# A change to a kernel

A Trainium2 kernel in Tile for eight cores. Each change is traced through the code before it is run; then its result is given, and at the end why.

## The inputs

From the reference program:

~~~python
kernel_name = 'mk_cond_resid_d2_seqx_r2_6880ef'
~~~

The reference program's inputs, by name, type and shape, before any split over the cores:

~~~text
x: bfloat16 [2, 2048, 512]
cond_1024: bfloat16 [2, 512]
L0_cond_W1: bfloat16 [512, 512]
L0_cond_b1: bfloat16 [512]
L0_cond_W2: bfloat16 [512, 512]
L0_cond_b2: bfloat16 [512]
L1_cond_W_z: bfloat16 [512, 512]
L1_cond_U_z: bfloat16 [512, 512]
L1_cond_C_z: bfloat16 [512, 512]
L1_cond_b_z: bfloat16 [512]
L1_cond_W_r: bfloat16 [512, 512]
L1_cond_U_r: bfloat16 [512, 512]
L1_cond_C_r: bfloat16 [512, 512]
L1_cond_b_r: bfloat16 [512]
L1_cond_W: bfloat16 [512, 512]
L1_cond_U: bfloat16 [512, 512]
L1_cond_C: bfloat16 [512, 512]
L1_cond_b: bfloat16 [512]
~~~

## The kernel

This version passes the check below.

~~~python
from concourse import mybir, bass
from concourse.libnrt import PhysicalAddress, get_dma_mask_from_physical, logical_to_physical_core_id
from concourse.masks import make_identity
AF = mybir.ActivationFunctionType
ALU = mybir.AluOpType
F32 = mybir.dt.float32
F16 = mybir.dt.float16
B16 = mybir.dt.bfloat16
GROUPS = [list(range(8))]
NSWEEP = 8
L = 4
def input_shard_spec():
    return {}
def _to_rank0(arm):
    rank = arm.logical % 8
    dst = logical_to_physical_core_id(arm.logical - rank, arm.node_id_4)
    mask = get_dma_mask_from_physical(arm.pa.phys, dst)
    return rank, PhysicalAddress.from_phys(dst, node_id=arm.node_id_4), mask
def kernel(tc, ins, outs):
    nc = tc.nc
    out = outs[0]
    pid = nc.partition_id()
    with tc.sbuf_pool(name="const", bufs=1) as cp, tc.sbuf_pool(name="work", bufs=3) as wp, tc.psum_pool(
        name="ps", bufs=1
    ) as pp:
        def bank(i, shape, dt=F32):
            return pp.tile(shape, dt, name=f"bank{i}", tag=f"b{i}")
        E_ = mybir.EngineType
        cond = cp.tile([2, 512], B16, name="cond")
        braw = cp.tile([20, 128], B16, name="braw")
        w1 = cp.tile([128, 4, 512], B16, name="w1")
        w2 = cp.tile([128, 4, 512], B16, name="w2")
        xs = cp.tile([128, 4, 512], B16, name="xs")
        bias_names = ["L0_cond_b1", "L0_cond_b2", "L1_cond_b_r", "L1_cond_b", "L1_cond_b_z"]
        W, U, CC, P, vme, v2 = {}, {}, {}, {}, {}, {}
        suffix = {"r": "_r", "h": "", "z": "_z"}
        for g in ("z", "h", "r"):
            W[g] = cp.tile([128, 4, 512], B16, name=f"W{g}")
            CC[g] = cp.tile([128, 4, 512], B16, name=f"C{g}")
            U[g] = cp.tile([128, 4, 512], B16, name=f"U{g}")
            P[g] = cp.tile([128, 4, 2, 4, 64], B16, name=f"P{g}")
        idx = (pid % 2) * 4 + pid // 2
        xv = ins["x"].rearrange("b (q p j) f -> (b q) p (j f)", q=4, p=128)
        with tc.manual_schedule(engines={E_.SP}):
            nc.sync.dma_start(out=cond[:], in_=ins["cond_1024"][:, :])
            def bias(i):
                nc.sync.dma_start(out=braw[4 * i : 4 * i + 4, :], in_=ins[bias_names[i]].rearrange("(m p) -> m p", p=128))
            for i, (t, nm) in enumerate(((w1, "L0_cond_W1"), (w2, "L0_cond_W2"))):
                tv = ins[nm].rearrange("(o p) i -> p o i", p=128)
                for lo in (0, 2):
                    nc.sync.dma_start(out=t[:, lo : lo + 2, :], in_=tv[:, lo : lo + 2, :])
                    bias(2 * i + lo // 2)
            bias(4)
            nc.sync.dma_start(out=xs[:].rearrange("p j f -> p (j f)"), in_=xv[bass.ds(idx, 1), :, :].rearrange("a p f -> (a p) f"))
            for t, nm in ((W, "W_z"), (CC, "C_z"), (W, "W"), (CC, "C"), (W, "W_r"), (CC, "C_r"), (U, "U_r"), (U, "U_z"), (U, "U")):
                g = {"z": "z", "r": "r"}.get(nm[-1], "h") if "_" in nm else "h"
                nc.sync.dma_start(out=t[g][:], in_=ins[f"L1_cond_{nm}"].rearrange("(k p) m -> p k m", p=128))
        warm = cp.tile([128, 1], F32, name="warm")
        ident = cp.tile([128, 128], B16, name="ident")
        AxT = cp.tile([128, 2, 4, 66], F16, name="AxT")
        BxT = cp.tile([128, 2, 4, 66], F16, name="BxT")
        Ax = [AxT[:, s] for s in range(2)]
        Bx = [BxT[:, s] for s in range(2)]
        carr = [cp.tile([128, 10, 4], F16, name=f"carr{k}") for k in range(NSWEEP - 2)]
        csend = [cp.tile([128, 4], F16, name=f"csend{k}") for k in range(NSWEEP - 2)]
        bsel = pid % 2
        ops = []
        def at(t, fn, *args):
            ops.append((t, len(ops), fn, args))
        def emit_ops():
            with tc.manual_schedule(engines={E_.PE, E_.Activation, E_.DVE, E_.Pool}):
                for _, _, fn, args in sorted(ops, key=lambda o: o[:2]):
                    fn(*args)
            ops.clear()
        def small(nm, dt=F32, shape=(128, 4, 2)):
            return cp.tile(list(shape), dt, name=nm)
        cT, bT = small("cT", B16), small("bT", F32, (128, 5, 4))
        hpre, hsg, h1 = small("hpre"), small("hsg"), small("h1", B16)
        gpre, gate2, gme = small("gpre"), small("gate2"), small("gme", F32, (128, 4))
        nvz = small("nvz", F32, (128, 4))
        w1T = cp.tile([128, 4, 512], B16, name="w1T")
        w2T = cp.tile([128, 4, 512], B16, name="w2T")
        pst = {}
        def start_dmas():
            make_identity(nc, ident[:])
            nc.gpsimd.memset(AxT[:], 0.0)
            nc.gpsimd.memset(BxT[:], 0.0)
            for t in carr:
                nc.gpsimd.memset(t[:, 0:2, :], 0.0)
            nc.vector.memset(warm[:], 0.0)
            nc.scalar.activation(warm[:], warm[:], AF.Sigmoid)
        def pe_warm(n):
            p_ = bank(7, [128, 128])
            for i in range(n):
                nc.tensor.matmul(p_[:], ident[:], ident[:], start=True, stop=True)
        def pe_cond():
            ps = pst["cond"] = bank(6, [128, 512], B16)
            for k in range(4):
                nc.tensor.transpose(ps[:, 2 * k : 2 * k + 2], cond[:, k * 128 : (k + 1) * 128], ident[:2, :2])
        def pe_bias():
            nc.tensor.transpose(pst["cond"][:, 8:28], braw[:], ident[:20, :20])
        def dve_cond():
            nc.vector.tensor_copy(cT[:].rearrange("p a b -> p (a b)"), pst["cond"][:, 0:8])
        def dve_bias():
            ps = pst["cond"]
            nc.vector.tensor_copy(bT[:].rearrange("p a b -> p (a b)"), ps[:, 8:28])
        def pe_tr(w, o, bi):
            p_ = pst["tr"] = bank(bi, [128, 512], B16)
            for i in range(4):
                nc.tensor.transpose(p_[:, i * 128 : (i + 1) * 128], w[:, o, i * 128 : (i + 1) * 128], ident[:])
        def ev_tr(wt_, o):
            dst = wt_[:, :, o * 128 : (o + 1) * 128]
            src = pst["tr"][:].rearrange("p (i c) -> p i c", i=4)
            if o % 2:
                nc.scalar.copy(dst, src)
            else:
                nc.vector.tensor_copy(dst, src)
        def small_mm(wt_, rhs, key, bi, ms=range(4)):
            if 0 in ms:
                pst[key] = bank(bi, [128, 8])
            p_ = pst[key]
            for m in ms:
                for k in range(4):
                    nc.tensor.matmul(p_[:, 2 * m : 2 * m + 2], wt_[:, k, m * 128 : (m + 1) * 128], rhs[:, k, :], start=(k == 0), stop=(k == 3))
        def biased(o, key, row):
            nc.vector.tensor_tensor(o[:], pst[key][:].rearrange("p (m b) -> p m b", b=2), bT[:, row, :].unsqueeze(2).to_broadcast([128, 4, 2]), op=ALU.add)
        def gate_h():
            biased(hpre, "h", 0)
            nc.scalar.activation(hsg[:], hpre[:], AF.Sigmoid)
            nc.vector.tensor_mul(h1[:], hsg[:], hpre[:])
        def gate_g():
            biased(gpre, "g", 1)
            nc.scalar.activation(gate2[:], gpre[:], AF.Sigmoid)
            nc.vector.tensor_scalar_add(gate2[:], gate2[:], 2.0)
            nc.vector.tensor_copy(gme[:].unsqueeze(2), gate2[:, :, bass.ds(bsel, 1)])
        x1t = cp.tile([128, 4, 512], F32, name="x1t")
        gbc = cp.tile([128, 512], F32, name="gbc")
        identf = cp.tile([128, 128], F32, name="identf")
        x1b = cp.tile([128, 4, 512], B16, name="x1b")
        def pe_x(m):
            p_ = pst["x", m] = bank((4, 5, 0, 1)[m], [128, 512], B16)
            for j in range(4):
                nc.tensor.transpose(p_[:, j * 128 : (j + 1) * 128], xs[:, j, m * 128 : (m + 1) * 128], ident[:])
        def ev_x1b(m):
            if m % 2:
                nc.scalar.activation(x1b[:, m, :], pst["x", m][:], AF.Copy, scale=gme[:, m : m + 1])
            else:
                nc.vector.tensor_scalar(x1b[:, m, :], pst["x", m][:], gme[:, m : m + 1], None, op0=ALU.mult)
        def pe_gbc():
            p_ = pst["gbc"] = bank(6, [128, 512])
            for m in range(4):
                nc.tensor.transpose(p_[:, m * 128 : (m + 1) * 128], gme[:, m : m + 1].to_broadcast([128, 128]), identf[:])
        def act_gbc():
            nc.scalar.copy(gbc[:], pst["gbc"][:])
        def pool_x1t(j, h):
            sl = slice(h * 256, (h + 1) * 256)
            nc.gpsimd.tensor_mul(x1t[:, j, sl], xs[:, j, sl], gbc[:, sl])
        izc = cp.tile([128, 4, 512], F16, name="izc")
        ihh = cp.tile([128, 4, 512], F16, name="ihh")
        def v_of(g):
            v2[g], vme[g] = small(f"v2{g}"), small(f"vme{g}", F32, (128, 4))
            biased(v2[g], g, {"r": 2, "h": 3, "z": 4}[g])
            nc.vector.tensor_copy(vme[g][:].unsqueeze(2), v2[g][:, :, bass.ds(bsel, 1)])
            if g == "z":
                nc.vector.tensor_scalar_mul(nvz[:], vme[g][:], -1.0)
        def pe_p(g, m, bi):
            p_ = pst[g, m] = bank(bi, [128, 512])
            for k in range(4):
                nc.tensor.matmul(p_[:], W[g][:, k, m * 128 : (m + 1) * 128], x1b[:, k, :], start=(k == 0), stop=(k == 3))
        def ev_p(g, m, vec):
            dst = P[g][:, :, :, m, :]
            src = pst[g, m][:].rearrange("p (j s c) -> p j s c", j=4, s=2)
            if vec:
                nc.vector.tensor_scalar(dst, src, vme[g][:, m : m + 1], None, op0=ALU.add)
            else:
                nc.scalar.activation(dst, src, AF.Identity, bias=vme[g][:, m : m + 1])
        def act_iz(m):
            nc.scalar.activation(izc[:, m, :], pst["z", m][:], AF.Sigmoid, scale=-1.0, bias=nvz[:, m : m + 1])
        def act_ih(m):
            nc.scalar.activation(ihh[:, m, :], pst["h", m][:], AF.Tanh, bias=vme["h"][:, m : m + 1])
        def pool_ia(m):
            a2 = wp.tile([128, 2, 128], F16, name="ia")
            zv = izc[:, m, :].rearrange("p (a e t) -> p a e t", a=2, e=2)
            nc.gpsimd.tensor_mul(a2[:], zv[:, :, 0, :], zv[:, :, 1, :])
            nc.gpsimd.tensor_mul(
                AxT[:, :, m, 2:66],
                a2[:, 0].rearrange("p (s c) -> p s c", s=2),
                a2[:, 1].rearrange("p (s c) -> p s c", s=2),
            )
        iq = [cp.tile([128, 512], F16, name=f"iq{m}") for m in range(4)]
        def dve_uq(m):
            u_ = wp.tile([128, 512], F16, name="iu")
            nc.vector.tensor_mul(u_[:], izc[:, m, :], ihh[:, m, :])
            nc.vector.tensor_sub(iq[m][:], ihh[:, m, :], u_[:])
        def dve_rec(ms):
            t1, q_ = {}, iq
            prev = {m: iq[m][:, 0:128] for m in ms}
            for j in range(1, 4):
                for m in ms:
                    t1[m] = wp.tile([128, 128], F16, name="it")
                    nc.vector.tensor_mul(t1[m][:], izc[:, m, j * 128 : (j + 1) * 128], prev[m])
                for m in ms:
                    if j < 3:
                        t2 = wp.tile([128, 128], F16, name="iv")
                        nc.vector.tensor_add(t2[:], t1[m][:], q_[m][:, j * 128 : (j + 1) * 128])
                        prev[m] = t2[:]
                    else:
                        nc.vector.tensor_add(
                            BxT[:, :, m, 2:66],
                            t1[m][:].rearrange("p (s c) -> p s c", s=2),
                            q_[m][:, j * 128 :].rearrange("p (s c) -> p s c", s=2),
                        )
        S = [[cp.tile([128, 266], F16, name=f"S{s}{i}") for i in range(2)] for s in range(2)]
        def starts(s, i):
            return S[s][i][:, 0:264].rearrange("p (m c) -> p m c", m=4)[:, :, 2:66]
        def ends(s, i):
            return S[s][i][:, 2:266].rearrange("p (m c) -> p m c", m=4)[:, :, 64:65]
        every = cp.tile([128, 8, 4, 512], B16, name="every")
        hfin = cp.tile([128, 4, 4, 128], F16, name="hfin")
        identh = cp.tile([128, 128], F16, name="identh")
        yt = cp.tile([128, 4, 512], B16, name="yt")
        NCAR = len(carr)
        carry_inc = {}
        with tc.collective(
            replica_groups=GROUPS, shared_outs=[t[:, 2:10, :] for t in carr], sems=NCAR
        ) as cc:
            def send_carry(sw, nxt):
                if sw < NCAR:
                    nc.gpsimd.tensor_copy(csend[sw][:].unsqueeze(2), ends(1, nxt))
                    inc = cc.remote_dma_broadcast_einops(carr[sw][:, 2:10, :], csend[sw][:], remote_sem=cc.sems[sw], repeat="R p f -> S p R f")
                    carry_inc[sw] = inc
            def wait_carry(sw):
                cc.wait_inc(cc.sems[sw], carry_inc[sw], acquire=[carr[sw][:, 2:10, :]])
            def scan(s, h, nxt):
                lo, hi = HALF[h]
                f = lambda t: t[:, lo:hi].rearrange("p m c -> p (m c)")
                nc.vector.tensor_tensor_scan(S[s][nxt][:, 1 + lo * 66 : 1 + hi * 66], f(Ax[s]), f(Bx[s]), 0.0, op0=ALU.mult, op1=ALU.add)
                if s == 0:
                    nc.gpsimd.tensor_copy(Bx[1][:, lo:hi, 1:2], ends(0, nxt)[:, lo:hi])
            HALF = ((0, 2), (2, 4))
            at(-0.9, start_dmas)
            at(0.0, pe_warm, 14)
            at(2.3, pe_cond)
            at(2.6, dve_cond)
            at(4.6, pe_bias)
            at(4.75, dve_bias)
            for o in range(4):
                at(2.5 + 0.4 * o, pe_tr, w1, o, o % 4)
                at(2.8 + 0.4 * o, ev_tr, w1T, o)
                at(3.4 + 0.4 * o, small_mm, w1T, cT, "h", 7, (o,))
                at(4.21 + 0.4 * o, pe_tr, w2, o, o % 4)
                at(4.51 + 0.4 * o, ev_tr, w2T, o)
                at(6.4 + 0.1 * o, small_mm, w2T, h1, "g", 7, (o,))
            at(5.0, gate_h)
            at(6.9, gate_g)
            at(0.0, nc.scalar.copy, identh[:], ident[:])
            at(0.0, nc.scalar.copy, identf[:], ident[:])
            at(8.0, pe_gbc)
            at(9.5, act_gbc)
            for m in range(4):
                at(6.85 + 0.25 * m, pe_x, m)
                at(7.3 + 0.25 * m, ev_x1b, m)
            for gi, g in enumerate(("z", "h", "r")):
                t0 = 8.6 + gi * 4.4
                tv = (10.2, 13.2, 15.0)[gi]
                at(tv, small_mm, CC[g], cT, g, 6)
                at(tv + 0.1, v_of, g)
                for m in range(4):
                    e = t0 + 1.05 * (m + 1)
                    at(e - 1.0, pe_p, g, m, (2, 3, 7, 4, 5, 0, 1)[(gi * 4 + m) % 7])
                    if g == "z":
                        at(max(e, t0 + 2.2) + 0.1 + 0.1 * m, act_iz, m)
                        at(max(e, t0 + 2.2) + 0.2 + 0.1 * m, ev_p, g, m, True)
                        at(max(e, t0 + 2.2) + 0.8 + 0.1 * m, pool_ia, m)
                    elif g == "h":
                        at(e + 0.2, act_ih, m)
                        at(e + 0.8, ev_p, g, m, False)
                        at(e + 1.0, dve_uq, m)
                        if m % 2:
                            at(e + 1.6, dve_rec, (m - 1, m))
                            for s in range(2):
                                at(e + 1.61 + 2.2 * s * (m == 1) + 0.01 * s, scan, s, m // 2, 1)
                    else:
                        at(e + 0.2, ev_p, g, m, False)
            at(99.0, send_carry, 0, 1)
            emit_ops()
            def mm(p_, g, rhs, with_p):
                if with_p is not None:
                    nc.tensor.matmul(p_[:].rearrange("p m c -> p (m c)"), ident[:], with_p.rearrange("p m c -> p (m c)"), start=True, stop=False)
                for m in range(4):
                    for k in range(4):
                        nc.tensor.matmul(
                            p_[:, m, :], U[g][:, k, m * 128 : (m + 1) * 128], rhs[:, k, :],
                            start=(with_p is None and k == 0), stop=(k == 3 and (m == 3 or with_p is None)),
                        )
            def wt(nm, dt=F16):
                return wp.tile([128, 4, 64], dt, name=nm)
            def pe_piece(j):
                p_ = pst["y"] = bank(6 + j % 2, [128, 512], F16)
                for m in range(4):
                    nc.tensor.transpose(p_[:, m * 128 : (m + 1) * 128], hfin[:, j, m, :], identh[:])
            def dve_piece(j):
                nc.vector.tensor_add(yt[:, j, :], pst["y"][:], x1t[:, j, :])
            def send_piece(j):
                for arm in tc.SwitchCoreId([E_.Pool], n=128):
                    rank, pa, mask = _to_rank0(arm)
                    if rank == 0:
                        if j == 0:
                            co.wait_entry_barrier(synchronizes=[every[:]])
                        else:
                            total = 0
                            for src in range(1, 8):
                                phys = logical_to_physical_core_id(arm.logical + src, arm.node_id_4)
                                total += bin(get_dma_mask_from_physical(phys, arm.pa.phys)).count("1")
                            co.wait_inc(co.sems[j - 1], total, acquire=[every[:, 1:8, j - 1, :]])
                    elif j < 4:
                        co.remote_dma(
                            every[:, rank, j, :], yt[:, j, :], remote_sem=co.sems[j],
                            pid=pa.pnc, routing_id=pa.rid, dma_engine_mask=mask,
                        )
            T = 3.7
            offs = ((0.0, 0.66, 1.72), (1.19, 2.38, 3.04))
            st = [starts(s, 1) for s in range(2)]
            A = [None, None]
            tl = [{}, {}]
            def mm_half(s, g, rhs, j, add=True):
                ps_ = [bank(2 * s + h, [128, 2, 64]) for h in range(2)]
                for h, (lo, hi) in enumerate(HALF if add else ()):
                    nc.tensor.matmul(ps_[h][:].rearrange("p m c -> p (m c)"), ident[:], P[g][:, j, s, lo:hi].rearrange("p m c -> p (m c)"), start=True, stop=False)
                for k0, k1 in HALF:
                    for h, (lo, hi) in enumerate(HALF):
                        for m in range(lo, hi):
                            for k in range(k0, k1):
                                nc.tensor.matmul(ps_[h][:, m - lo, :], U[g][:, k, m * 128 : (m + 1) * 128], rhs[:, k, :], start=(not add and k == 0 and m == lo), stop=(k == 3 and m == hi - 1))
                return ps_
            def pe_r(s, j):
                tl[s]["pr"] = mm_half(s, "r", st[s], j, s == 0)
                tl[s]["r"], tl[s]["rp"] = wt(f"r{s}"), wt(f"rp{s}")
                if s == 1:
                    tl[s]["ra"] = wt(f"ra{s}", F32)
            def dve_ra(s, h, j):
                lo, hi = HALF[h]
                nc.vector.tensor_add(tl[s]["ra"][:, lo:hi], tl[s]["pr"][h][:], P["r"][:, j, s, lo:hi])
            def act_r(s, h):
                lo, hi = HALF[h]
                nc.scalar.activation(tl[s]["r"][:, lo:hi], tl[s]["ra"][:, lo:hi] if s else tl[s]["pr"][h][:], AF.Sigmoid)
            def dve_r(s, h):
                lo, hi = HALF[h]
                nc.vector.tensor_mul(tl[s]["rp"][:, lo:hi], tl[s]["r"][:, lo:hi], st[s][:, lo:hi])
            def pe_z(s, j):
                pz = tl[s]["pz"] = bank(4 + s, [128, 4, 64])
                mm(pz, "z", st[s], P["z"][:, j, s] if s else None)
                tl[s]["zc"] = wt(f"zc{s}")
                tl[s]["za"] = pz if s else wt(f"za{s}", F32)
            def dve_za(s, j):
                nc.vector.tensor_add(tl[s]["za"][:], tl[s]["pz"][:], P["z"][:, j, s])
            def act_zc(s):
                nc.scalar.activation(tl[s]["zc"][:], tl[s]["za"][:], AF.Sigmoid, scale=-1.0)
            def pool_a(s, j):
                zc = tl[s]["zc"]
                if j == 0:
                    A[s] = zc[:]
                elif j == 3:
                    nc.gpsimd.tensor_mul(Ax[s][:, :, 2:66], A[s], zc[:])
                else:
                    An = wt(f"A{s}")
                    nc.gpsimd.tensor_mul(An[:], A[s], zc[:])
                    A[s] = An[:]
            def pool_ap(s, cur):
                tl[s]["ap"] = wt(f"ap{s}")
                nc.gpsimd.tensor_mul(tl[s]["ap"][:], A[s], starts(s, cur))
            def pool_w(s):
                tl[s]["w"] = wt(f"w{s}")
                nc.gpsimd.tensor_sub(tl[s]["w"][:], st[s], tl[s]["ap"][:])
            def pe_h(s, j):
                tl[s]["ph"] = mm_half(s, "h", tl[s]["rp"], j)
                tl[s].update(hh=wt(f"hh{s}"), d=wt(f"d{s}"), zd=wt(f"zd{s}"))
            def act_h(s, h):
                lo, hi = HALF[h]
                nc.scalar.activation(tl[s]["hh"][:, lo:hi], tl[s]["ph"][h][:], AF.Tanh)
            def dve_d(s, h, off):
                lo, hi = HALF[h]
                src = tl[s]["w"] if off else st[s]
                nc.vector.tensor_sub(tl[s]["d"][:, lo:hi], src[:, lo:hi], tl[s]["hh"][:, lo:hi])
            def dve_zd(s, h):
                lo, hi = HALF[h]
                nc.vector.tensor_mul(tl[s]["zd"][:, lo:hi], tl[s]["zc"][:, lo:hi], tl[s]["d"][:, lo:hi])
            def dve_pn(s, h, j, last):
                lo, hi = HALF[h]
                if h == 0:
                    tl[s]["pn"] = hfin[:, j, :, s * 64 : (s + 1) * 64] if last else wt(f"pn{s}")[:]
                nc.vector.tensor_add(tl[s]["pn"][:, lo:hi], tl[s]["hh"][:, lo:hi], tl[s]["zd"][:, lo:hi])
                if h == 1:
                    st[s] = tl[s]["pn"]
            def pool_carry(sw):
                wait_carry(sw - 1)
                nc.gpsimd.tensor_copy(
                    Bx[0][:, :, 1:2].rearrange("p m o -> p (m o)"),
                    carr[sw - 1][:, bass.ds(pid, 1), :].rearrange("p o m -> p (o m)"),
                )
            def dve_b(s, h):
                lo, hi = HALF[h]
                nc.vector.tensor_add(Bx[s][:, lo:hi, 2:66], tl[s]["hh"][:, lo:hi], tl[s]["zd"][:, lo:hi])
            def dve_scan(s, h, nxt):
                lo, hi = HALF[h]
                f = lambda t: t[:, lo:hi].rearrange("p m c -> p (m c)")
                nc.vector.tensor_tensor_scan(S[s][nxt][:, 1 + lo * 66 : 1 + hi * 66], f(Ax[s]), f(Bx[s]), 0.0, op0=ALU.mult, op1=ALU.add)
                if s == 0:
                    nc.gpsimd.tensor_copy(Bx[1][:, lo:hi, 1:2], ends(0, nxt)[:, lo:hi])
                if h == 1:
                    st[s] = starts(s, nxt)
            for i in range(8):
                at(0.6 + i // 4 * (4 * T + 0.5) + 0.7 * (i % 4), pool_x1t, i // 2, i % 2)
            def plan(sw):
                last = sw == NSWEEP - 1
                cur, nxt = sw % 2, (sw + 1) % 2
                for j in range(L):
                    base = ((sw - 1) * L + j) * T + (sw - 1) * 0.5
                    end = j == L - 1 and not last
                    for s in range(2):
                        tr, tz, th = (base + o for o in offs[s])
                        at(tr, pe_r, s, j)
                        at(tz, pe_z, s, j)
                        at(th, pe_h, s, j)
                        ra = 0.0 if s == 0 else 0.38
                        for h in range(2):
                            if s == 1:
                                at(tr + 0.60 + 0.19 * h, dve_ra, s, h, j)
                            at(tr + 0.73 + ra + 0.16 * h, act_r, s, h)
                            at(tr + 1.10 + ra + 0.14 * h, dve_r, s, h)
                            at(th + 0.73 + 0.16 * h, act_h, s, h)
                            at(th + 1.02 + 0.14 * h, dve_d, s, h, end)
                            at(th + 1.30 + 0.14 * h, dve_zd, s, h)
                        za = tz + (0.73 if s == 0 else 0.40)
                        if s == 0:
                            at(za, dve_za, s, j)
                        at(za + 0.47, act_zc, s)
                        if not last:
                            at(za + 0.80, pool_a, s, j)
                            if j == L - 2:
                                at(za + 0.81, pool_ap, s, cur)
                            if j == L - 1:
                                at(tr + 0.01, pool_w, s)
                        for h in range(2):
                            if end:
                                at(th + 1.58 + 0.14 * h, dve_b, s, h)
                                at(th + 1.73 + 0.2 * h, dve_scan, s, h, nxt)
                            else:
                                at(th + 1.58 + 0.14 * h, dve_pn, s, h, j, last)
                        if end:
                            if s == 0:
                                at(base + 0.9, pool_carry, sw)
                            else:
                                at(th + 2.0, send_carry, sw, nxt)
                    if last:
                        at(base + T + 1.7, pe_piece, j)
                        at(base + T + 2.2, dve_piece, j)
                        at(base + T + 2.9, send_piece, j)
                        if j == L - 1:
                            at(base + T + 3.0, send_piece, L)
            for sw in range(1, NSWEEP - 1):
                plan(sw)
            emit_ops()
        with tc.collective(replica_groups=GROUPS, shared_outs=[every[:]], sems=4) as co:
            plan(NSWEEP - 1)
            emit_ops()
        ov = out.rearrange("b (q p j) f -> b q p j f", q=4, p=128)
        for arm in tc.SwitchCoreId([E_.SP], n=128):
            if arm.logical % 8:
                continue
            for j in range(4):
                nc.sync.dma_start(out=ov[0, 0, :, j, :], in_=yt[:, j, :])
                ev = every[:, :, j, :].rearrange("p (q b) f -> p q b f", b=2)
                nc.sync.dma_start(out=ov[0, 1:4, :, j, :].rearrange("q p f -> p q f"), in_=ev[:, 1:4, 0, :])
                nc.sync.dma_start(out=ov[1, :, :, j, :].rearrange("q p f -> p q f"), in_=ev[:, :, 1, :])
~~~

## The check

Each version is built for the chip and then run in the instruction-level simulator with its race detector on. The run must end, and the outputs must be finite and agree with the reference within bounds. A version can fail by a data race, a semaphore race, a deadlock, NaN or inf, wrong values, a read of memory that it has not written, or a refusal by the build. The simulator fills memory that was never written with NaN and refuses most reads of bytes that still belong to an earlier tile. Tile gives a tile its slot at its first write; tiles of one tag take their slots in the order in which the code first writes them, while other ready work may be reordered; a deadlock over slots is found when the kernel is built.

## Change 1, to the kernel above

~~~diff
--- before.py
+++ after.py
@@ -9,6 +9,7 @@
 GROUPS = [list(range(8))]
 NSWEEP = 8
 L = 4
+TOL = 2.0**-6
 def input_shard_spec():
     return {}
 def _to_rank0(arm):
@@ -61,8 +62,8 @@
         BxT = cp.tile([128, 2, 4, 66], F16, name="BxT")
         Ax = [AxT[:, s] for s in range(2)]
         Bx = [BxT[:, s] for s in range(2)]
-        carr = [cp.tile([128, 10, 4], F16, name=f"carr{k}") for k in range(NSWEEP - 2)]
-        csend = [cp.tile([128, 4], F16, name=f"csend{k}") for k in range(NSWEEP - 2)]
+        carr = [cp.tile([128, 10, 4], F16, name=f"carr{k}") for k in range(NSWEEP - 1)]
+        csend = [cp.tile([128, 4], F16, name=f"csend{k}") for k in range(NSWEEP - 1)]
         bsel = pid % 2
         ops = []
         def at(t, fn, *args):
@@ -216,6 +217,10 @@
         def ends(s, i):
             return S[s][i][:, 2:266].rearrange("p (m c) -> p m c", m=4)[:, :, 64:65]
         every = cp.tile([128, 8, 4, 512], B16, name="every")
+        cnt = cp.tile([128, 4], F16, name="cnt")
+        chk = cp.tile([128, 8, 4], F16, name="chk")
+        ones = cp.tile([128, 1], F16, name="ones")
+        flag = cp.tile([1, 1], mybir.dt.int32, name="flag")
         hfin = cp.tile([128, 4, 4, 128], F16, name="hfin")
         identh = cp.tile([128, 128], F16, name="identh")
         yt = cp.tile([128, 4, 512], B16, name="yt")
@@ -239,6 +244,8 @@
                     nc.gpsimd.tensor_copy(Bx[1][:, lo:hi, 1:2], ends(0, nxt)[:, lo:hi])
             HALF = ((0, 2), (2, 4))
             at(-0.9, start_dmas)
+            at(0.0, nc.gpsimd.memset, cnt[:], 0.0)
+            at(0.0, nc.gpsimd.memset, ones[:], 1.0)
             at(0.0, pe_warm, 14)
             at(2.3, pe_cond)
             at(2.6, dve_cond)
@@ -306,7 +313,7 @@
                     rank, pa, mask = _to_rank0(arm)
                     if rank == 0:
                         if j == 0:
-                            co.wait_entry_barrier(synchronizes=[every[:]])
+                            co.wait_entry_barrier(synchronizes=[every[:], chk[:]])
                         else:
                             total = 0
                             for src in range(1, 8):
@@ -411,6 +418,32 @@
                     st[s] = starts(s, nxt)
             for i in range(8):
                 at(0.6 + i // 4 * (4 * T + 0.5) + 0.7 * (i % 4), pool_x1t, i // 2, i % 2)
+            def accepted(eng, col, a, b, shape):
+                d, q, e = (wp.tile(shape, F16, name=f"ck{col}{i}") for i in range(3))
+                eng.tensor_sub(d[:], a, b)
+                eng.tensor_mul(q[:], d[:], d[:])
+                eng.tensor_scalar(e[:], q[:], TOL * TOL, None, op0=ALU.is_le)
+                with nc.allow_low_precision("counts up to 256 are exact in fp16"):
+                    nc.vector.tensor_reduce(
+                        cnt[:, col : col + 1], e[:], axis=mybir.AxisListType.XY if len(shape) == 3 else mybir.AxisListType.X, op=ALU.add
+                    )
+            def check_stream(s, cur):
+                nxt_start = S[s][cur][:, 2:266].rearrange("p (m c) -> p m c", m=4)[:, :, 1:65]
+                accepted(nc.vector, s, hfin[:, 3, :, s * 64 : (s + 1) * 64], nxt_start, [128, 4, 64])
+            def check_carry(cur):
+                got = carr[NSWEEP - 2][:, bass.ds(pid, 1), :].rearrange("p o m -> p (o m)")
+                accepted(nc.gpsimd, 2, got, starts(0, cur)[:, :, 0:1].rearrange("p m o -> p (m o)"), [128, 4])
+            def send_check():
+                inc = co.remote_dma_broadcast_einops(chk[:], cnt[:], remote_sem=co.sems[4], repeat="R p f -> S p R f")
+                co.wait_inc(co.sems[4], inc, acquire=[chk[:]])
+            def verdict():
+                tot = wp.tile([128, 1], F32, name="tot")
+                bad = wp.tile([128, 1], F16, name="bad")
+                nc.vector.tensor_reduce(tot[:], chk[:], axis=mybir.AxisListType.XY, op=ALU.add)
+                nc.vector.tensor_scalar(bad[:], tot[:], 8 * (2 * 256 + 4) - 0.5, None, op0=ALU.is_lt)
+                p_ = bank(0, [128, 1])
+                nc.tensor.matmul(p_[0:1, :], bad[:], ones[:], start=True, stop=True)
+                nc.vector.tensor_copy(flag[:], p_[0:1, :])
             def plan(sw):
                 last = sw == NSWEEP - 1
                 cur, nxt = sw % 2, (sw + 1) % 2
@@ -457,11 +490,17 @@
                         at(base + T + 2.2, dve_piece, j)
                         at(base + T + 2.9, send_piece, j)
                         if j == L - 1:
-                            at(base + T + 3.0, send_piece, L)
+                            at(base + 1.0, check_carry, cur)
+                            at(base + T + 1.69, check_stream, 0, cur)
+                            at(base + T + 1.71, check_stream, 1, cur)
+                            at(base + T + 3.0, send_check)
+                            at(base + T + 3.1, send_piece, L)
+                            at(base + T + 6.0, verdict)
             for sw in range(1, NSWEEP - 1):
                 plan(sw)
+            at((NSWEEP - 2) * (L * T + 0.5) + 3.0, wait_carry, NSWEEP - 2)
             emit_ops()
-        with tc.collective(replica_groups=GROUPS, shared_outs=[every[:]], sems=4) as co:
+        with tc.collective(replica_groups=GROUPS, shared_outs=[every[:], chk[:]], sems=5) as co:
             plan(NSWEEP - 1)
             emit_ops()
         ov = out.rearrange("b (q p j) f -> b q p j f", q=4, p=128)
@@ -473,3 +512,58 @@
                 ev = every[:, :, j, :].rearrange("p (q b) f -> p q b f", b=2)
                 nc.sync.dma_start(out=ov[0, 1:4, :, j, :].rearrange("q p f -> p q f"), in_=ev[:, 1:4, 0, :])
                 nc.sync.dma_start(out=ov[1, :, :, j, :].rearrange("q p f -> p q f"), in_=ev[:, :, 1, :])
+        fail = nc.values_load(flag[0:1, 0:1], min_val=0, max_val=128)
+        xblk = ins["x"].rearrange("b (n p) f -> (b n) p f", p=128)
+        oblk = out.rearrange("b (n p) f -> (b n) p f", p=128)
+        with tc.If(fail > 0), tc.sbuf_pool(name="fb", bufs=1) as fb:
+            hs = fb.tile([128, 4, 2], F32, name="hs")
+            h16 = fb.tile([128, 4, 2], F16, name="h16")
+            nc.vector.memset(hs[:], 0.0)
+            nc.vector.memset(h16[:], 0.0)
+            xf = fb.tile([128, 128, 4, 2], F32, name="xf")
+            xh = fb.tile([128, 4, 2, 128], B16, name="xh")
+            yb = fb.tile([128, 128, 4, 2], B16, name="yb")
+            PB = {g: fb.tile([128, 128, 4, 2], F32, name=f"PB{g}") for g in P}
+            with tc.For_i(0, 16, 1) as tb:
+                for b in range(2):
+                    xb = fb.tile([128, 512], B16, name=f"xb{b}")
+                    nc.sync.dma_start(out=xb[:], in_=xblk[bass.ds(tb + 16 * b, 1), :, :].rearrange("a p f -> (a p) f"))
+                    p_ = bank(4 + b, [128, 512], B16)
+                    for m in range(4):
+                        sl = slice(m * 128, (m + 1) * 128)
+                        nc.tensor.transpose(p_[:, sl], xb[:, sl], ident[:])
+                        nc.vector.tensor_scalar(xf[:, :, m, b], p_[:, sl], gate2[:, m, b : b + 1], None, op0=ALU.mult)
+                        nc.vector.tensor_copy(xh[:, m, b, :], xf[:, :, m, b])
+                for g in P:
+                    for m in range(4):
+                        p_ = bank(m, [128, 256])
+                        for k in range(4):
+                            nc.tensor.matmul(p_[:], W[g][:, k, m * 128 : (m + 1) * 128], xh[:, k].rearrange("p b t -> p (b t)"), start=(k == 0), stop=(k == 3))
+                        for b in range(2):
+                            nc.vector.tensor_scalar(PB[g][:, :, m, b], p_[:, b * 128 : (b + 1) * 128], v2[g][:, m, b : b + 1], None, op0=ALU.add)
+                with tc.For_i(0, 128, 1) as t:
+                    def pre(g, rhs, bi):
+                        p_ = bank(bi, [128, 4, 2])
+                        for m in range(4):
+                            for k in range(4):
+                                nc.tensor.matmul(p_[:, m, :], U[g][:, k, m * 128 : (m + 1) * 128], rhs[:, k, :], start=(k == 0), stop=(k == 3))
+                        a_ = fb.tile([128, 4, 2], F32, name=f"a{g}")
+                        nc.vector.tensor_add(a_[:].unsqueeze(1), p_[:].unsqueeze(1), PB[g][:, bass.ds(t, 1), :, :])
+                        return a_
+                    rr, rp, zc, hh, dd = (fb.tile([128, 4, 2], F16 if i == 1 else F32, name=f"f{i}") for i in range(5))
+                    nc.scalar.activation(rr[:], pre("r", h16, 0)[:], AF.Sigmoid)
+                    nc.vector.tensor_mul(rp[:], rr[:], hs[:])
+                    nc.scalar.activation(zc[:], pre("z", h16, 1)[:], AF.Sigmoid, scale=-1.0)
+                    nc.scalar.activation(hh[:], pre("h", rp, 2)[:], AF.Tanh)
+                    nc.vector.tensor_sub(dd[:], hs[:], hh[:])
+                    nc.vector.tensor_mul(dd[:], dd[:], zc[:])
+                    nc.vector.tensor_add(hs[:], hh[:], dd[:])
+                    nc.vector.tensor_copy(h16[:], hs[:])
+                    nc.vector.tensor_add(yb[:, bass.ds(t, 1), :, :], hs[:].unsqueeze(1), xf[:, bass.ds(t, 1), :, :])
+                for b in range(2):
+                    p_ = bank(6 + b, [128, 512], B16)
+                    for m in range(4):
+                        nc.tensor.transpose(p_[:, m * 128 : (m + 1) * 128], yb[:, :, m, b], ident[:])
+                    yo = fb.tile([128, 512], B16, name=f"yo{b}")
+                    nc.vector.tensor_copy(yo[:], p_[:])
+                    nc.sync.dma_start(out=oblk[bass.ds(tb + 16 * b, 1), :, :].rearrange("a p f -> (a p) f"), in_=yo[:])
~~~

### Trace

1. The hunks in order.
 - `TOL` is a new constant.
 - `carr` and `csend` grow from 6 to 7 tiles, so `NCAR` is 7 and the first collective gets 7 semaphores.
 - `cnt`, `chk`, `ones` and `flag` are new in `const`.
 - Two Pool memsets are added at time 0.0.
 - The entry barrier also names `chk`.
 - New helpers `accepted`, `check_stream`, `check_carry`, `send_check`, `verdict` add work tags `ck00..ck22`, `tot`, `bad`, and one more use of `b0`.
 - `plan` schedules them in the last sweep.
 - `wait_carry` for index 6 is added, and the second collective gets 5 semaphores.
 - The tail adds `values_load`, `tc.If`, a pool `fb`, two nested `For_i`, banks 0 to 7, and DMAs to `out`.

2. The seventh carry. `send_carry(sw, nxt)` tests `sw < NCAR`; it now fires for 6. Sweep 6, j=3 has base = 23*3.7 + 2.5 = 87.6, th = 90.64, so the send is at 92.64. The added wait is at 6*15.3 + 3.0 = 94.8, later on the Pool list, so `carry_inc[6]` exists. Index 6 has its own semaphore and is waited for once. The first wait, sweep 1, still consumes index 0; a middle one, sweep 4, consumes index 3. Is slot 0:2 of the new tile written? `for t in carr:` memsets it. This closes.

3. `check_carry`. Sweep 7 has cur = 1. `starts(0, 1)[:, :, 0:1]` is column 2 of each 66-wide block of `S[0][1]`, the scan of `Bx` column 1, which holds the carry put in by sweep 6's `pool_carry`. It is compared with `carr[6][:, bass.ds(pid, 1), :]`, the same indexing as `pool_carry`. Pid 0 reads slot 0, zeros; pid 5 reads slot 5; pid 7 reads slot 7. All are written. The Pool operands are SBUF, so the rule that GpSimd has no PSUM access is respected.

4. `check_stream`. Columns 2:266 regrouped and sliced 1:65 are block columns 3 to 66. For block 3 the last is 198+66 = 264, inside the 266-wide tile, and scan output covers columns 1 to 264. `hfin[:, 3, :, ...]` is written by `dve_pn` of j=3: th+1.58+0.14 is base+4.76 for s=1, against the check at base+5.41. Stream 0 is earlier. These bytes exist in time order on DVE.

5. Counts. Each stream contributes at most 256, exact in fp16, and the carry 4. Column 3 of `cnt` is the memset zero. Eight ranks give 8*516 = 4128 in the F32 `tot`; the threshold is 4127.5. The `cnt` reduce into F16 sits under `allow_low_precision`. `bad` is F16 `[128,1]`, `ones` is F16 `[128,1]`, and the product lands in `p_[0:1, :]`. VectorE reads that PSUM value into int32 SBUF. Operands are legal.

6. `send_check` uses `co.sems[4]`, which pieces do not touch; they use 0 to 3. Every rank broadcasts and waits for `inc`. On Pool, pieces 0 to 3 precede it, so rank 0 has already executed its entry barrier naming `chk`. How the broadcast helper itself handles peers' entry is not printed; the first collective uses the same helper with no explicit barrier call. Nothing shown makes a cycle: the send precedes the wait on each rank.

7. The tail is indented with `ov = out...`, inside `const` and `work`. Is there room for `fb` while both remain open? The `If` body is built regardless of the runtime flag, so this space is required. Sizes are bytes per partition, padded to 32.

8. `const`:
 - `cond` 1024, `braw` 256, `w1`, `w2`, `xs` 12288: 13568.
 - W, C, U, P for three gates, 12*4096 = 49152: 62720.
 - `warm` 32, `ident` 256, `AxT` and `BxT` 2112: 65120.
 - `carr` 7*96 = 672, `csend` 7*32 = 224: 66016.
 - `cT` 32, `bT` 96, `hpre`, `hsg`, `h1`, `gpre`, `gate2`, `gme`, `nvz` 224: 66368.
 - `w1T`, `w2T` 8192, `x1t` 8192: 82752.
 - `gbc` 2048, `identf` 512, `x1b` 4096: 89408.
 - `izc`, `ihh` 8192, `v2` and `vme` 192, `iq` 4096: 101888.
 - `S` 4*544 = 2176, `every` 32768: 136832.
 - `hfin` 4096, `identh` 256, `yt` 4096: 145280.
 - `cnt` 32, `chk` 64, `ones` 32, `flag` 32: 145440.

9. `work`, three slots each. `ia` 512, `iu` 1024, `it` 256, `iv` 256 make 2048. The `wt` tags are twenty F16 tiles of 512 (r, rp, zc, A, ap, w, hh, d, zd, pn for two streams) plus F32 `ra1` and `za0` of 1024, making 12288. Times three: 43008. New: six check tags of 512 times three are 9216, three small ones 288, `tot` and `bad` 192, making 9696. Work total 52704, running total 198144.

10. `fb`: `hs` and `h16` 64, `xf` 128*8*4 = 4096, `xh` 2048, `yb` 2048, three `PB` 12288, two `xb` 2048, two `yo` 2048, three `a` tiles 96, five `f` tiles 160. Sum 24896. The grand total is 198144 + 24896 = 223040.

11. The Trainium skill's SBUF page gives 224 KiB active per partition, of which about 208 KiB remains after the 16 KiB DMA-descriptor scratch: 212992 bytes. The total exceeds it by 10048. It would fit only in the full 229376. The version before held 188448 less two small tiles, so it fit easily. Does any pool end earlier? The `with` that opens `const` and `work` encloses the tail, and the old tiles `W`, `U`, `ident`, `gate2`, `v2` are read there from `const`. The suspicion stands: the slot areas do not fit together.

12. The remaining places. `gate2` and `v2` are written with both batch columns. `p_` in `pre` has shape `[128, 4, 2]` and `unsqueeze(1)` matches `PB[g][:, bass.ds(t, 1), :, :]`. Each accumulation group in a bank runs its k from 0 to 3 before the next m starts, so clearing by `first_mm` (the Trainium skill's PSUM page) loses no open sum. Eight bank tags fill eight banks, with no new tag. The fallback's `out` writes follow the first ones as tracked DRAM accesses. No fault appears here.

13. Weighing. Protocol and arithmetic of the check close by the printed lines, except the unseen broadcast helper. The space sum is met first, at build, and on every schedule; it depends on the 16 KiB scratch being reserved, as the cited page has it. The forecast is a refusal by the build for lack of SBUF when `fb` is placed.

Verdict before the run: the build refuses it (chance of passing: 30 in 100).

### Result

The version was refused by the build.

~~~text
ValueError: Not enough space for pool "fb" with 24.3125 kb per partition, max_allocated=0 in MemoryType.SB. There was 14.34375 kb per partition left
Pool allocated at kernel.py:619
~~~

## Trying a fix

Steps 10 and 11 found this fault: the 24896 bytes of `fb` are the message's 24.3125 kb, against 14.34375 kb, 14688 bytes, left. A repair must free 10208 bytes. Tiles dead by the tail (`x1t`, `x1b`, `w1T`) have matching dtypes and can hold fallback buffers.

~~~diff
--- before.py
+++ after.py
@@ -522,7 +522,8 @@
             nc.vector.memset(h16[:], 0.0)
             xf = fb.tile([128, 128, 4, 2], F32, name="xf")
-            xh = fb.tile([128, 4, 2, 128], B16, name="xh")
-            yb = fb.tile([128, 128, 4, 2], B16, name="yb")
-            PB = {g: fb.tile([128, 128, 4, 2], F32, name=f"PB{g}") for g in P}
+            xh = x1b[:, :, 0:256].rearrange("p k (b t) -> p k b t", b=2)
+            yb = w1T[:, 0:2, :].rearrange("p a (t m b) -> p (a t) m b", m=4, b=2)
+            PB = {g: x1t[:, 2 * i : 2 * i + 2, :].rearrange("p a (t m b) -> p (a t) m b", m=4, b=2) for i, g in enumerate(("z", "h"))}
+            PB["r"] = fb.tile([128, 128, 4, 2], F32, name="PBr")
             with tc.For_i(0, 16, 1) as tb:
                 for b in range(2):
~~~

Two `PB` buffers move into `x1t` and save 8192 bytes; `xh` and `yb` save 2048 each. `fb` then needs 12608 of 14688 bytes. The old contents have no reader left in the tail, and the views are disjoint with unchanged shapes and dtypes. The risks are a runtime slice of a regrouped view, and a fault in the nested loops, the runtime load or the check's broadcast that the refusal hid. The space total is certain; those later parts are not. Chance of passing: 66 in 100.

The patched version passed the check.

The run confirms that `fb` now fits and the build accepts the reused tiles; not run on a chip. It does not show whether the `tc.If(fail > 0)` body ran, so the fallback's values are unproven. The patch cures the fault, adds no needless order and keeps all of the change. Moving `xh` and `yb` was one more than needed: beside the 8192 bytes, either one's 2048 reaches 10208, and no run separated them.

## Why change 1 failed

Pools open at the same time must fit together. The tail is indented inside the `with` that opens `const` and `work`, so both still hold their bytes when `fb` is placed, and the run-time `tc.If(fail > 0)` saves none. The rule comes from the allocation at build; before the change no SBUF pool was opened after those two. The reuse is sound because the last reads, of `x1t` in `dve_piece`, `x1b` in `pe_p` and `w1T` in the `"h"` product, all precede the tail in code order.

On a chip. The build refuses this version, so no program exists and nothing reaches a chip.

The trace in hindsight. Steps 7 to 11 decided it. Step 11 "exceeds it by 10048": the message gives 10208, so 160 bytes fewer were left than the page's approximate limit gives, for a reason that is not printed. Step 11 "188448 less two small tiles": six small tiles go, one `carr`, one `csend` (128) and `cnt`, `chk`, `ones`, `flag` (160), which makes 188160. Step 6 "waits for `inc`": by default `wait_inc` executes nothing and holds no engine; later accesses of `chk` wait. Step 6 left the broadcast helper's entry handling open. The patched version keeps those calls unchanged and passes. No second fault appeared.

To carry over. When a change adds a pool nested inside open pools, even under a run-time condition, add its padded bytes to every pool still open, each tag times its `bufs`, and look for dead tiles that could lend their space.
